# Three gated graph steps with residual add and layer normalisation

A Trainium2 kernel in raw Bass, and a series of changes to it. Each change is traced through the code, then its result is given.

The 64 batches are processed in four rounds of four slots, 512 rows to a slot, and each round has twelve frames: three gated update steps for each slot. The sync engine loads rows, moves 32×32 blocks from `hb` to `hn` and stores results, while the tensor engine forms the neighbour sums from unsplit fp32 operands and the gate products from split high and low float32r parts, all into four two-bank PSUM buffers. The scalar engine runs sigmoid, tanh, the high-part copies and the final normalisation; the vector engine does the state updates, block transposes and statistics; the gpsimd engine adds the residual and computes scale and shift. Each engine runs its own instruction list with its repeated middle part in a `Fori` loop. Counting semaphores, whose thresholds come mostly from `frames`, `moves` and `turn`, order the engines.

## The reference

~~~python
import numpy as np
import jax
import jax.numpy as jnp
def _softmax(x, axis=-1):
    return jax.nn.softmax(x, axis=axis)
def _gelu(x):
    return jax.nn.gelu(x, approximate=True)
def _silu(x):
    return jax.nn.silu(x)
def _sigmoid(x):
    return jax.nn.sigmoid(x)
def _layernorm(x, axis=-1, eps=1e-05):
    m = jnp.mean(x, axis=axis, keepdims=True)
    v = jnp.var(x, axis=axis, keepdims=True)
    return (x - m) / jnp.sqrt(v + eps)
def _scatter_add(tgt, idx, src, axis=0):
    return tgt.at[idx].add(src)
def _segment_sum(src, seg, n):
    return jax.ops.segment_sum(src, seg, n)
kernel_name = 'mk_adj_resnorm_d1_adj_r2_10e70f'
def setup_inputs(seed: int=0):
    np.random.seed(seed)
    _w = jnp.asarray
    def _rec_inputs():
        import jax
        import jax.numpy as jnp
        _gk = jax.random.key(seed)
        x = 7.22e-05 + 1 * jax.random.normal(jax.random.fold_in(_gk, 1), (64, 128, 256), jnp.float32)
        _a = jax.random.bernoulli(jax.random.fold_in(_gk, 2), 0.125, (128, 128))
        _a = jnp.logical_or(_a, jnp.swapaxes(_a, -1, -2))
        _a = jnp.logical_or(_a, jnp.eye(128, dtype=bool))
        _af = _a.astype(jnp.float32)
        _af = _af * jax.random.uniform(jax.random.fold_in(_gk, 3), (128, 128), jnp.float32, 0.05, 0.00390622)
        adj = _af
        return (x, adj)
    x, adj = _rec_inputs()
    def _L0_gnn_setup():
        import jax, jax.numpy as jnp
        import numpy as np
        B, N, D, T = (64, 128, 256, 3)
        def _lin(v, W, b):
            return jnp.einsum('...i,oi->...o', v, W) + b
        key = jax.random.key(seed)
        ks = jax.random.split(key, 12)
        s2 = 1.0 / np.sqrt(2 * D)
        s1 = 1.0 / np.sqrt(D)
        return {'x': jax.random.normal(ks[0], (B, N, D), jnp.float32), 'in_mat': jax.random.uniform(ks[1], (N, N), jnp.float32) / N, 'out_mat': jax.random.uniform(ks[2], (N, N), jnp.float32) / N, 'w3_w': jax.random.normal(ks[3], (D, 2 * D), jnp.float32) * s2, 'w3_b': jnp.zeros((D,), jnp.float32), 'u3_w': jax.random.normal(ks[4], (D, D), jnp.float32) * s1, 'u3_b': jnp.zeros((D,), jnp.float32), 'w4_w': jax.random.normal(ks[5], (D, 2 * D), jnp.float32) * s2, 'w4_b': jnp.zeros((D,), jnp.float32), 'w5_w': jax.random.normal(ks[6], (D, 2 * D), jnp.float32) * s2, 'w5_b': jnp.zeros((D,), jnp.float32), 'u5_w': jax.random.normal(ks[7], (D, D), jnp.float32) * s1, 'u5_b': jnp.zeros((D,), jnp.float32)}
    _L0_gnn_all = _L0_gnn_setup()
    _L0_gnn_in = {k: v for k, v in _L0_gnn_all.items() if k in ('w3_w', 'w3_b', 'u3_w', 'u3_b', 'w4_w', 'w4_b', 'w5_w', 'w5_b', 'u5_w', 'u5_b')}
    del _L0_gnn_all
    return {'x': x, 'adj': adj, 'L0_gnn_w3_w': _L0_gnn_in['w3_w'], 'L0_gnn_w3_b': _L0_gnn_in['w3_b'], 'L0_gnn_u3_w': _L0_gnn_in['u3_w'], 'L0_gnn_u3_b': _L0_gnn_in['u3_b'], 'L0_gnn_w4_w': _L0_gnn_in['w4_w'], 'L0_gnn_w4_b': _L0_gnn_in['w4_b'], 'L0_gnn_w5_w': _L0_gnn_in['w5_w'], 'L0_gnn_w5_b': _L0_gnn_in['w5_b'], 'L0_gnn_u5_w': _L0_gnn_in['u5_w'], 'L0_gnn_u5_b': _L0_gnn_in['u5_b']}
def reference(x, adj, L0_gnn_w3_w, L0_gnn_w3_b, L0_gnn_u3_w, L0_gnn_u3_b, L0_gnn_w4_w, L0_gnn_w4_b, L0_gnn_w5_w, L0_gnn_w5_b, L0_gnn_u5_w, L0_gnn_u5_b):
    import jax
    import jax.numpy as jnp
    def _L0_gnn_ref(x, in_mat, out_mat, w3_w, w3_b, u3_w, u3_b, w4_w, w4_b, w5_w, w5_b, u5_w, u5_b):
        import jax, jax.numpy as jnp
        import numpy as np
        B, N, D, T = (64, 128, 256, 3)
        def _lin(v, W, b):
            return jnp.einsum('...i,oi->...o', v, W) + b
        h = x
        for _ in range(T):
            a_in = jnp.einsum('nm,bmd->bnd', in_mat, h)
            a_out = jnp.einsum('nm,bmd->bnd', out_mat, h)
            av = jnp.concatenate([a_in, a_out], axis=-1)
            z = jax.nn.sigmoid(_lin(av, w3_w, w3_b) + _lin(h, u3_w, u3_b))
            r = jax.nn.sigmoid(_lin(av, w4_w, w4_b) + _lin(h, u3_w, u3_b))
            hv = jnp.tanh(_lin(av, w5_w, w5_b) + _lin(r * h, u5_w, u5_b))
            h = (1.0 - z) * h + z * hv
        return h
    x = _layernorm(x + _L0_gnn_ref(x, adj, adj, L0_gnn_w3_w, L0_gnn_w3_b, L0_gnn_u3_w, L0_gnn_u3_b, L0_gnn_w4_w, L0_gnn_w4_b, L0_gnn_w5_w, L0_gnn_w5_b, L0_gnn_u5_w, L0_gnn_u5_b), axis=-1)
    return x
_drawn_inputs = setup_inputs
def setup_inputs(seed=0):
    import zlib
    import numpy as np
    out = dict(_drawn_inputs(seed))
    spreads = {'L0_gnn_w3_b': (0.0, 0.442),
     'L0_gnn_u3_b': (0.0, 0.387),
     'L0_gnn_w4_b': (0.0, 0.8),
     'L0_gnn_w5_b': (0.0, 0.1),
     'L0_gnn_u5_b': (0.0, 0.1)}
    factors = {'L0_gnn_w4_w': 3.296}
    for name, (base, spread) in spreads.items():
        noise = np.random.default_rng([zlib.crc32(name.encode()), seed]).standard_normal(out[name].shape)
        drawn = base * np.exp(spread * noise) if base else spread * noise
        out[name] = jnp.asarray(drawn.astype(out[name].dtype))
    for name, factor in factors.items():
        out[name] = (out[name] * factor).astype(out[name].dtype)
    return out
~~~

## The kernel

This version passes the check below.

~~~python
from contextlib import ExitStack
import concourse.bass as bass
from concourse import mybir
F32 = mybir.dt.float32
F32R = mybir.dt.float32r
ALU = mybir.AluOpType
ACT = mybir.ActivationFunctionType
STEPS = 3
SLOTS = 4
P = 128
EPS = 1e-5
def build(nc, x, adj, w3_w, w3_b, u3_w, u3_b, w4_w, w4_b, w5_w, w5_b, u5_w, u5_b, out):
    B, N, D = x.shape
    ROWS = 512
    GB = ROWS // N
    C = D // P
    HB = GB // 2
    HALF = ROWS // 2
    FR = STEPS * SLOTS
    ROUNDS = B // (GB * SLOTS)
    BLK = 32
    QUADS = P // BLK
    NBLK = ROWS // BLK
    DMA = 16
    assert N == P and C == 2 and GB == 4 and ROUNDS * GB * SLOTS == B
    x_rows = x.rearrange("b n d -> n b d")
    x_blocks = x.rearrange("b n d -> (b n) d").rearrange("(k r) (c q f) -> q r c k f", r=BLK, c=C, f=BLK)
    out_rows = out.rearrange("b n d -> n b d")
    ctx = ExitStack()
    with ctx:
        def sb(name, shape, dt=F32):
            return ctx.enter_context(nc.sbuf_tensor(name, shape, dt))
        def ps(name):
            return ctx.enter_context(nc.psum_tensor(name, [P, 2, ROWS], F32))
        def sem(name):
            return ctx.enter_context(nc.semaphore(name))
        ident = sb("ident", [P, P])
        neg_half = sb("neg_half", [P, GB])
        wide = [sb(f"wide{k}", [P, C, 2 * D]) for k in range(3)]
        square = [sb(f"square{k}", [P, C, D]) for k in range(2)]
        wsum = [sb(f"wsum{k}", [P, C, D]) for k in range(3)]
        adj_in = sb("adj_in", [P, N])
        bias_rows = sb("bias_rows", [5 * C, P])
        bias_in = sb("bias_in", [P, 5, C])
        bias = sb("bias", [P, 3, C])
        wt_hi = [sb(f"wt_hi{k}", [P, C, D], F32R) for k in range(5)]
        wt_lo = [sb(f"wt_lo{k}", [P, C, D], F32R) for k in range(5)]
        adjT = sb("adjT", [P, N])
        W3, W4, W5, U3, U5 = range(5)
        BZ, BR, BV = range(3)
        xT = [sb(f"xT{q}", [P, C, ROWS]) for q in range(SLOTS)]
        hT = [sb(f"hT{q}", [P, C, ROWS]) for q in range(SLOTS)]
        hn = [sb(f"hn{q}", [P, C, GB, P]) for q in range(SLOTS)]
        stats = [sb(f"stats{q}", [P, GB, 6]) for q in range(SLOTS)]
        meanvar = [sb(f"meanvar{q}", [P, GB, 2]) for q in range(SLOTS)]
        var_eps = [sb(f"var_eps{q}", [P, GB]) for q in range(SLOTS)]
        neg_mean = [sb(f"neg_mean{q}", [P, GB]) for q in range(SLOTS)]
        rstd = [sb(f"rstd{q}", [P, GB]) for q in range(SLOTS)]
        shift = [sb(f"shift{q}", [P, GB]) for q in range(SLOTS)]
        x_in = [sb(f"x_in{k}", [P, GB, D]) for k in range(2)]
        x_blk = [sb(f"x_blk{k}", [P, C, NBLK, BLK]) for k in range(2)]
        hb = [sb(f"hb{k}", [P, C, GB, QUADS, BLK]) for k in range(2)]
        z = [sb(f"z{k}", [P, C, ROWS]) for k in range(2)]
        y = [sb(f"y{k}", [P, GB, D]) for k in range(2)]
        hT_hi = sb("hT_hi", [P, C, ROWS], F32R)
        hT_lo = sb("hT_lo", [P, C, ROWS], F32R)
        aT_hi = sb("aT_hi", [P, C, ROWS], F32R)
        aT_lo = sb("aT_lo", [P, C, ROWS], F32R)
        u_sb = sb("u_sb", [P, C, ROWS])
        rh = sb("rh", [P, C, ROWS])
        rh_hi = sb("rh_hi", [P, C, ROWS], F32R)
        rh_lo = sb("rh_lo", [P, C, ROWS], F32R)
        dz = sb("dz", [P, C, ROWS])
        ps_v, ps_uz, ps_a, ps_r = ps("ps_v"), ps("ps_uz"), ps("ps_a"), ps("ps_r")
        def f32(t):
            return t.bitcast(F32)
        def half(t, h):
            return t[:, :, h * HALF:(h + 1) * HALF]
        def by_chunk(bank):
            return bank.rearrange("p (c r) -> p c r", c=C)
        def by_batch(bank):
            return bank.rearrange("p (b d) -> p b d", b=HB)
        w_loaded = [sem(f"w_loaded{k}") for k in range(5)]
        adj_loaded, bias_loaded = sem("adj_loaded"), sem("bias_loaded")
        ident_zero, ident_ready, neg_half_ready = sem("ident_zero"), sem("ident_ready"), sem("neg_half_ready")
        adjT_ready = sem("adjT_ready")
        wsum_ready, bias_ready = sem("wsum_ready"), sem("bias_ready")
        bias_transposed, bias_copied = sem("bias_transposed"), sem("bias_copied")
        adj_transposed = sem("adj_transposed")
        wt_transposed, wt_hi_ready, wt_lo_ready = sem("wt_transposed"), sem("wt_hi_ready"), sem("wt_lo_ready")
        x_loaded = [sem(f"x_loaded{k}") for k in range(2)]
        blocks_loaded = [sem(f"blocks_loaded{k}") for k in range(2)]
        stored = [sem(f"stored{k}") for k in range(2)]
        xT_ready = [sem(f"xT_ready{q}") for q in range(SLOTS)]
        xh_ready = [sem(f"xh_ready{q}") for q in range(SLOTS)]
        moved = [sem(f"moved{q}") for q in range(SLOTS)]
        stats_ready = [sem(f"stats_ready{q}") for q in range(SLOTS)]
        meanvar_ready = [sem(f"meanvar_ready{q}") for q in range(SLOTS)]
        var_eps_ready = [sem(f"var_eps_ready{q}") for q in range(SLOTS)]
        neg_mean_ready = [sem(f"neg_mean_ready{q}") for q in range(SLOTS)]
        rstd_ready = [sem(f"rstd_ready{q}") for q in range(SLOTS)]
        shift_ready = [sem(f"shift_ready{q}") for q in range(SLOTS)]
        normed = [sem(f"normed{q}") for q in range(SLOTS)]
        hb_ready = sem("hb_ready")
        y_transposed = sem("y_transposed")
        hT_hi_ready = sem("hT_hi_ready")
        hT_lo_ready = sem("hT_lo_ready")
        a_ready = sem("a_ready")
        a_hi_ready = sem("a_hi_ready")
        a_lo_ready = sem("a_lo_ready")
        u_ready = sem("u_ready")
        u_copied = sem("u_copied")
        rpre_ready = sem("rpre_ready")
        rsum_ready = sem("rsum_ready")
        r_ready = sem("r_ready")
        zpre_ready = sem("zpre_ready")
        z_ready = sem("z_ready")
        rh_ready = sem("rh_ready")
        rh_hi_ready = sem("rh_hi_ready")
        rh_lo_ready = sem("rh_lo_ready")
        vpre_ready = sem("vpre_ready")
        v_ready = sem("v_ready")
        d_ready = sem("d_ready")
        zd_ready = sem("zd_ready")
        h_ready = sem("h_ready")
        pool_passed, dve_passed = sem("pool_passed"), sem("dve_passed")
        def frames(i, j):
            return FR * i + (j + 1)
        def moves(i, j):
            return QUADS ** 2 * DMA * (STEPS * i + j // SLOTS + 1)
        def turn(i, q):
            return SLOTS // 2 * i + (q // 2 + 1)
        def frame_before(i, j):
            return (i, j - 1) if j > 0 else (i - 1, FR - 1)
        def h_of(j):
            return xT[j] if j < SLOTS else hT[j % SLOTS]
        PREPARED = (U3, W4, W3, W5, U5)
        wt_bank = {U3: ps_r[:, 0, :], W4: ps_v[:, 0, :], W3: ps_v[:, 1, :], W5: ps_a[:, 0, :], U5: ps_a[:, 1, :]}
        adj_bank = ps_r[:, 1, 0:N]
        bias_bank = ps_r[:, 1, N:N + 5 * C]
        block = ctx.enter_context(nc.Block())
        @block.sync
        def _(sp):
            def load_blocks(i, q):
                for f in range(QUADS):
                    sp.dma_start(x_blk[q % 2][f * BLK:(f + 1) * BLK, :, :, :],
                                 x_blocks[f, :, :, bass.ds((SLOTS * i + q) * NBLK, NBLK), :])\
                      .then_inc(blocks_loaded[q % 2], DMA)
            def load_rows(i, q):
                sp.dma_start(x_in[q % 2][:, :, :],
                             x_rows[:, bass.ds((SLOTS * i + q) * GB, GB), :]).then_inc(x_loaded[q % 2], DMA)
            def load(i, q):
                oi, oq = (i, q - 2) if q >= 2 else (i - 1, q + 2)
                sp.wait_ge(xT_ready[oq], oi + 1)
                load_blocks(i, q)
                sp.wait_ge(a_ready, 2 * frames(oi, oq))
                load_rows(i, q)
            def move(i, j):
                sp.wait_ge(hb_ready, frames(i, j))
                for n in range(QUADS):
                    for f in range(QUADS):
                        sp.dma_start(hn[j % SLOTS][n * BLK:(n + 1) * BLK, :, :, f * BLK:(f + 1) * BLK],
                                     hb[j % 2][f * BLK:(f + 1) * BLK, :, :, n, :]).then_inc(moved[j % SLOTS], DMA)
            def store(i, q):
                sp.wait_ge(normed[q], GB * (i + 1))
                sp.dma_start(out_rows[:, bass.ds((SLOTS * i + q) * GB, GB), :],
                             y[q % 2][:, :, :]).then_inc(stored[q % 2], DMA)
            def frame(i, j, carry):
                if j < 2:
                    load(i, j + 2)
                if carry and 1 <= j <= SLOTS:
                    store(i - 1, j - 1)
                if carry or j > 0:
                    move(*frame_before(i, j))
            for k in range(2):
                sp.sem_inc(stored[k], DMA)
            wide_in = [w3_w, w4_w, w5_w]
            sp.dma_start(adj_in[:, :], adj).then_inc(adj_loaded, DMA)
            load_blocks(0, 0)
            load_rows(0, 0)
            for k in (W4, W3, W5):
                sp.dma_start(wide[k][:, :, :],
                             wide_in[k].rearrange("(c p) i -> p c i", p=P)).then_inc(w_loaded[k], DMA)
            load_blocks(0, 1)
            load_rows(0, 1)
            EARLY = SLOTS + 1
            for j in range(EARLY):
                frame(0, j, False)
            with sp.Fori(1, ROUNDS) as i:
                load(i, 0)
                load(i, 1)
                for j in range(EARLY, FR):
                    frame(i - 1, j, True)
                for j in range(EARLY):
                    frame(i, j, True)
            last = ROUNDS - 1
            for j in range(EARLY, FR):
                frame(last, j, True)
            for q in range(SLOTS - 1):
                store(last, q)
            for hf in range(2):
                part = slice(hf * HB, (hf + 1) * HB)
                sp.wait_ge(normed[SLOTS - 1], GB * last + HB * (hf + 1))
                sp.dma_start(out_rows[:, B - GB + hf * HB:B - GB + (hf + 1) * HB, :],
                             y[1][:, part, :]).then_inc(stored[1], DMA)
            sp.wait_ge(stored[0], DMA * (SLOTS // 2 * ROUNDS + 1))
            sp.wait_ge(stored[1], DMA * (SLOTS // 2 * ROUNDS + 2))
        @block.tensor
        def _(pe):
            def product(dst, lhs_hi, lhs_lo, rhs_hi, rhs_lo, first, last):
                nc.tensor.matmul(dst, lhs_lo, rhs_hi, start=first, stop=False, skip_group_check=True)
                nc.tensor.matmul(dst, lhs_hi, rhs_lo, start=False, stop=False, skip_group_check=True)
                return nc.tensor.matmul(dst, lhs_hi, rhs_hi, start=False, stop=last, skip_group_check=True)
            def dense(dst, k, oc, hi, lo, start, stop):
                for kc in range(C):
                    cols = slice(oc * P, (oc + 1) * P)
                    done = product(dst[:, oc, :], wt_hi[k][:, kc, cols], wt_lo[k][:, kc, cols],
                                   hi[:, kc, :], lo[:, kc, :], start and kc == 0, stop and kc == C - 1)
                return done
            def aggregate(i, j):
                q = j % SLOTS
                if j < SLOTS:
                    pe.wait_ge(x_loaded[q % 2], DMA * turn(i, q))
                else:
                    pe.wait_ge(moved[q], moves(i, j - SLOTS))
                for hf in range(2):
                    bank = by_chunk(ps_a[:, hf, :])
                    for bb in range(HB):
                        b = hf * HB + bb
                        for c in range(C):
                            h_nodes = x_in[q % 2][:, b, c * P:(c + 1) * P] if j < SLOTS else hn[q][:, c, b, :]
                            done = nc.tensor.matmul(bank[:, c, bb * N:(bb + 1) * N], h_nodes,
                                                    adjT[:, :], start=True, stop=True)
                    done.then_inc(a_ready, 1)
            def u_product(i, j):
                pe.wait_ge(hT_hi_ready, C * frames(i, j))
                pe.wait_ge(hT_lo_ready, C * frames(i, j))
                for oc in range(C):
                    dense(ps_uz, U3, oc, hT_hi, hT_lo, True, True).then_inc(u_ready, 1)
            def first_half(i, j):
                aggregate(i, j)
                pe.wait_ge(z_ready, C * frames(*frame_before(i, j)))
                u_product(i, j)
            def gate_r(i, j):
                pe.wait_ge(a_hi_ready, 2 * frames(i, j))
                pe.wait_ge(a_lo_ready, 2 * frames(i, j))
                for oc in range(C):
                    dense(ps_r, W4, oc, aT_hi, aT_lo, True, True).then_inc(rpre_ready, 1)
            def gate_z(i, j):
                for oc in range(C):
                    pe.wait_ge(u_copied, C * frames(i, j) - 1 + oc)
                    dense(ps_uz, W3, oc, aT_hi, aT_lo, False, True).then_inc(zpre_ready, 1)
            def value(i, j, carry):
                for oc in range(C):
                    if carry or j > 0:
                        pe.wait_ge(d_ready, C * frames(*frame_before(i, j)) - 1 + oc)
                    dense(ps_v, W5, oc, aT_hi, aT_lo, True, False)
            def second_half(i, j, carry):
                gate_r(i, j)
                gate_z(i, j)
                value(i, j, carry)
            def candidate(i, j):
                pe.wait_ge(rh_hi_ready, C * frames(i, j))
                pe.wait_ge(rh_lo_ready, C * frames(i, j))
                for oc in range(C):
                    dense(ps_v, U5, oc, rh_hi, rh_lo, False, True).then_inc(vpre_ready, 1)
            def transpose_weight(k):
                if k in (U3, U5):
                    pe.wait_ge(w_loaded[k], DMA)
                    src = square[k - U3]
                else:
                    pe.wait_ge(wsum_ready, (W4, W3, W5).index(k) + 1)
                    src = wsum[k]
                dst = wt_bank[k].rearrange("p (c o) -> p c o", c=C)
                for kc in range(C):
                    for oc in range(C):
                        done = nc.tensor.transpose(dst[:, kc, oc * P:(oc + 1) * P],
                                                   src[:, oc, kc * P:(kc + 1) * P], ident[:, :])
                done.then_inc(wt_transposed, 1)
            def weight_ready(k):
                pe.wait_ge(wt_hi_ready, PREPARED.index(k) + 1)
                pe.wait_ge(wt_lo_ready, PREPARED.index(k) + 1)
            def first_round():
                pe.wait_ge(ident_ready, 1)
                pe.wait_ge(adj_loaded, DMA)
                nc.tensor.transpose(adj_bank, adj_in[:, :], ident[:, :]).then_inc(adj_transposed, 1)
                transpose_weight(U3)
                pe.wait_ge(adjT_ready, 1)
                aggregate(0, 0)
                transpose_weight(W4)
                weight_ready(U3)
                u_product(0, 0)
                pe.wait_ge(bias_loaded, 5 * DMA)
                nc.tensor.transpose(bias_bank, bias_rows[:, :],
                                    ident[0:5 * C, 0:5 * C]).then_inc(bias_transposed, 1)
                transpose_weight(W3)
                weight_ready(W4)
                pe.wait_ge(bias_copied, 1)
                gate_r(0, 0)
                transpose_weight(W5)
                weight_ready(W3)
                gate_z(0, 0)
                transpose_weight(U5)
                weight_ready(W5)
                value(0, 0, False)
                weight_ready(U5)
                first_half(0, 1)
                candidate(0, 0)
                for j in range(1, FR):
                    second_half(0, j, False)
                    if j < FR - 1:
                        first_half(0, j + 1)
                        candidate(0, j)
            first_round()
            with pe.Fori(1, ROUNDS) as i:
                first_half(i, 0)
                candidate(i - 1, FR - 1)
                for j in range(FR):
                    second_half(i, j, True)
                    if j < FR - 1:
                        first_half(i, j + 1)
                        candidate(i, j)
            last, q = ROUNDS - 1, SLOTS - 1
            candidate(last, FR - 1)
            for c in range(C):
                pe.wait_ge(h_ready, C * frames(last, FR - 1) - 1 + c)
                for b in range(GB):
                    done = nc.tensor.transpose(by_batch(ps_r[:, b // HB, :])[:, b % HB, c * P:(c + 1) * P],
                                               hT[q][:, c, b * N:(b + 1) * N], ident[:, :])
                    if c == C - 1 and b % HB == HB - 1:
                        done.then_inc(y_transposed, 1)
        @block.scalar
        def _(act):
            def split_first_half(i, j):
                for hf in range(2):
                    a_high(i, j, hf)
                copy_u(i, j)
            def a_high(i, j, hf):
                act.wait_ge(a_ready, 2 * frames(i, j) - 1 + hf)
                nc.scalar.copy(half(aT_hi, hf), by_chunk(ps_a[:, hf, :])).then_inc(a_hi_ready, 1)
            def h_high(i, j, c):
                if j < SLOTS:
                    act.wait_ge(xT_ready[j], i + 1)
                else:
                    act.wait_ge(h_ready, C * frames(i, j - SLOTS) - 1 + c)
                nc.scalar.copy(hT_hi[:, c, :], h_of(j)[:, c, :]).then_inc(hT_hi_ready, 1)
            def copy_u(i, j):
                for oc in range(C):
                    act.wait_ge(u_ready, C * frames(i, j) - 1 + oc)
                    nc.scalar.copy(u_sb[:, oc, :], ps_uz[:, oc, :]).then_inc(u_copied, 1)
            def tanh_v(i, j):
                for oc in range(C):
                    act.wait_ge(vpre_ready, C * frames(i, j) - 1 + oc)
                    nc.scalar.activation(ps_v[:, oc, :], ps_v[:, oc, :], ACT.Tanh,
                                         bias=bias[:, BV, oc:oc + 1]).then_inc(v_ready, 1)
            def normalise(i, q):
                act.wait_ge(shift_ready[q], i + 1)
                act.wait_ge(stored[q % 2], DMA * turn(i, q))
                for b in range(GB):
                    nc.scalar.activation(y[q % 2][:, b, :].rearrange("p (c f) -> p c f", c=C),
                                         hn[q][:, :, b, :], ACT.Identity, bias=shift[q][:, b:b + 1],
                                         scale=rstd[q][:, b:b + 1]).then_inc(normed[q], 1)
            def frame(i, j, carry, following):
                if carry or j > 0:
                    tanh_v(*frame_before(i, j))
                if carry and j < SLOTS:
                    normalise(i - 1, j)
                for oc in range(C):
                    if following:
                        h_high(*following, oc)
                    act.wait_ge(rsum_ready, C * frames(i, j) - 1 + oc)
                    nc.scalar.activation(ps_r[:, oc, :], ps_r[:, oc, :], ACT.Sigmoid,
                                         bias=bias[:, BR, oc:oc + 1]).then_inc(r_ready, 1)
                for oc in range(C):
                    act.wait_ge(zpre_ready, C * frames(i, j) - 1 + oc)
                    if (carry or j >= 2) and oc == 0:
                        act.wait_ge(zd_ready, C * frames(i, j - 2))
                    nc.scalar.activation(z[j % 2][:, oc, :], ps_uz[:, oc, :], ACT.Sigmoid,
                                         bias=bias[:, BZ, oc:oc + 1]).then_inc(z_ready, 1)
                    act.wait_ge(rh_ready, C * frames(i, j) - 1 + oc)
                    nc.scalar.copy(rh_hi[:, oc, :], rh[:, oc, :]).then_inc(rh_hi_ready, 1)
                if following:
                    split_first_half(*following)
            def weight_high(k):
                act.wait_ge(wt_transposed, PREPARED.index(k) + 1)
                nc.scalar.copy(wt_hi[k][:, :, :], wt_bank[k].rearrange("p (c o) -> p c o", c=C))\
                  .then_inc(wt_hi_ready, 1)
            act.dma_start(square[0][:, :, :], u3_w.rearrange("(c p) i -> p c i", p=P)).then_inc(w_loaded[U3], DMA)
            act.dma_start(square[1][:, :, :], u5_w.rearrange("(c p) i -> p c i", p=P)).then_inc(w_loaded[U5], DMA)
            for n, b in enumerate((w3_b, u3_b, w4_b, w5_b, u5_b)):
                act.dma_start(bias_rows[C * n:C * (n + 1), :], b.rearrange("(c p) -> c p", p=P)).then_inc(bias_loaded, DMA)
            act.wait_ge(adj_transposed, 1)
            nc.scalar.copy(adjT[:, :], adj_bank).then_inc(adjT_ready, 1)
            weight_high(U3)
            for c in range(C):
                h_high(0, 0, c)
            for hf in range(2):
                a_high(0, 0, hf)
            weight_high(W4)
            copy_u(0, 0)
            act.wait_ge(bias_transposed, 1)
            nc.scalar.copy(bias_in[:, :, :], bias_bank.rearrange("p (n c) -> p n c", c=C)).then_inc(bias_copied, 1)
            weight_high(W3)
            weight_high(W5)
            weight_high(U5)
            act.wait_ge(bias_ready, 3)
            for j in range(FR - 1):
                frame(0, j, False, (0, j + 1))
            with act.Fori(1, ROUNDS) as i:
                frame(i - 1, FR - 1, False, (i, 0))
                for j in range(FR - 1):
                    frame(i, j, True, (i, j + 1))
            last = ROUNDS - 1
            frame(last, FR - 1, False, None)
            normalise(last, 0)
            tanh_v(last, FR - 1)
            normalise(last, 1)
            normalise(last, 2)
            q = SLOTS - 1
            act.wait_ge(stored[1], DMA * turn(last, q))
            for hf in range(2):
                act.wait_ge(shift_ready[q], last + 1 + hf)
                for b in range(hf * HB, (hf + 1) * HB):
                    nc.scalar.activation(y[1][:, b, :], by_batch(ps_r[:, hf, :])[:, b % HB, :], ACT.Identity,
                                         bias=shift[q][:, b:b + 1], scale=rstd[q][:, b:b + 1]).then_inc(normed[q], 1)
        @block.vector
        def _(dve):
            def statistics(i, q):
                dve.wait_ge(moved[q], moves(i, FR - SLOTS + q))
                for b in range(GB):
                    nc.vector.bn_stats(stats[q][:, b, :], hn[q][:, :, b, :]).then_inc(stats_ready[q], 1)
                dve.wait_ge(stats_ready[q], GB * (i + 1))
                dve.sem_inc(dve_passed, 1)
                for b in range(GB):
                    nc.vector.bn_aggr(meanvar[q][:, b, :], stats[q][:, b, :]).then_inc(meanvar_ready[q], 1)
            def transpose_x(i, q):
                dve.wait_ge(blocks_loaded[q % 2], QUADS * DMA * turn(i, q))
                nc.vector.transpose(xT[q][:, :, :].rearrange("p c r -> p (c r)"),
                                    x_blk[q % 2][:, :, :, :].rearrange("p c k f -> p (c k f)")).then_inc(xT_ready[q], 1)
            def transpose_blocks(i, j, again):
                dve.wait_ge(h_ready, C * frames(i, j))
                if again:
                    bi, bj = (i, j - 2) if j >= 2 else (i - 1, j - 2 + FR)
                    dve.wait_ge(moved[bj % SLOTS], moves(bi, bj))
                nc.vector.transpose(hb[j % 2][:, :, :, :, :].rearrange("p c b n f -> p (c b n f)"),
                                    hT[j % SLOTS][:, :, :].rearrange("p c r -> p (c r)")).then_inc(hb_ready, 1)
            def a_low(i, j, hf):
                dve.wait_ge(a_hi_ready, 2 * frames(i, j) - 1 + hf)
                nc.vector.tensor_tensor(half(aT_lo, hf), by_chunk(ps_a[:, hf, :]), f32(half(aT_hi, hf)),
                                        ALU.subtract).then_inc(a_lo_ready, 1)
            def v_minus_h(i, j, c):
                dve.wait_ge(v_ready, C * frames(i, j) - 1 + c)
                nc.vector.tensor_tensor(dz[:, c, :], ps_v[:, c, :], h_of(j)[:, c, :],
                                        ALU.subtract).then_inc(d_ready, 1)
            def times_z(i, j, c):
                dve.wait_ge(d_ready, C * frames(i, j) - 1 + c)
                nc.vector.tensor_tensor(dz[:, c, :], dz[:, c, :], z[j % 2][:, c, :],
                                        ALU.mult).then_inc(zd_ready, 1)
            def new_h(i, j, c):
                dve.wait_ge(zd_ready, C * frames(i, j) - 1 + c)
                base = h_of(j)
                if j >= FR - SLOTS:
                    base = xT[j % SLOTS]
                    dve.wait_ge(xh_ready[j % SLOTS], i + 1)
                nc.vector.tensor_tensor(hT[j % SLOTS][:, c, :], dz[:, c, :], base[:, c, :],
                                        ALU.add).then_inc(h_ready, 1)
            def add_u(i, j, c):
                dve.wait_ge(rpre_ready, C * frames(i, j) - 1 + c)
                dve.wait_ge(u_copied, C * frames(i, j) - 1 + c)
                nc.vector.tensor_tensor(ps_r[:, c, :], ps_r[:, c, :], u_sb[:, c, :],
                                        ALU.add).then_inc(rsum_ready, 1)
            def times_r(i, j, c):
                dve.wait_ge(r_ready, C * frames(i, j) - 1 + c)
                nc.vector.tensor_tensor(rh[:, c, :], ps_r[:, c, :], h_of(j)[:, c, :],
                                        ALU.mult).then_inc(rh_ready, 1)
            def rh_low(i, j, c):
                dve.wait_ge(rh_hi_ready, C * frames(i, j) - 1 + c)
                nc.vector.tensor_tensor(rh_lo[:, c, :], rh[:, c, :], f32(rh_hi[:, c, :]),
                                        ALU.subtract).then_inc(rh_lo_ready, 1)
            def h_low(i, j, c):
                dve.wait_ge(hT_hi_ready, C * frames(i, j) - 1 + c)
                nc.vector.tensor_tensor(hT_lo[:, c, :], h_of(j)[:, c, :], f32(hT_hi[:, c, :]),
                                        ALU.subtract).then_inc(hT_lo_ready, 1)
            def frame(i, j, carry, following):
                before = carry or j > 0
                if following and following[1] < SLOTS:
                    transpose_x(*following)
                if before:
                    bi, bj = frame_before(i, j)
                    v_minus_h(bi, bj, 0)
                    times_z(bi, bj, 0)
                    v_minus_h(bi, bj, 1)
                    new_h(bi, bj, 0)
                    times_z(bi, bj, 1)
                add_u(i, j, 0)
                if before:
                    new_h(bi, bj, 1)
                add_u(i, j, 1)
                for c in range(C):
                    if following:
                        h_low(*following, c)
                    times_r(i, j, c)
                rh_low(i, j, 0)
                rh_low(i, j, 1)
                if before:
                    transpose_blocks(bi, bj, carry or bj >= 2)
                if j == FR - 1:
                    statistics(i, 0)
                elif carry and j < SLOTS - 1:
                    statistics(i - 1, j + 1)
                if following:
                    for hf in range(2):
                        a_low(*following, hf)
            def sum_halves(k):
                dve.wait_ge(w_loaded[k], DMA)
                nc.vector.tensor_tensor(wsum[k][:, :, :], wide[k][:, :, 0:D], wide[k][:, :, D:2 * D],
                                        ALU.add).then_inc(wsum_ready, 1)
            def weight_low(k):
                dve.wait_ge(wt_hi_ready, PREPARED.index(k) + 1)
                nc.vector.tensor_tensor(wt_lo[k][:, :, :], wt_bank[k].rearrange("p (c o) -> p c o", c=C),
                                        f32(wt_hi[k][:, :, :]), ALU.subtract).then_inc(wt_lo_ready, 1)
            transpose_x(0, 0)
            weight_low(U3)
            for c in range(C):
                h_low(0, 0, c)
            sum_halves(W4)
            for hf in range(2):
                a_low(0, 0, hf)
            weight_low(W4)
            sum_halves(W3)
            dve.wait_ge(bias_copied, 1)
            for b, (l, r) in ((BZ, (0, 1)), (BR, (2, 1)), (BV, (3, 4))):
                nc.vector.tensor_tensor(bias[:, b, :], bias_in[:, l, :], bias_in[:, r, :],
                                        ALU.add).then_inc(bias_ready, 1)
            weight_low(W3)
            sum_halves(W5)
            weight_low(W5)
            weight_low(U5)
            for j in range(FR - 1):
                frame(0, j, False, (0, j + 1))
            with dve.Fori(1, ROUNDS) as i:
                frame(i - 1, FR - 1, True, (i, 0))
                for j in range(FR - 1):
                    frame(i, j, True, (i, j + 1))
            last = ROUNDS - 1
            frame(last, FR - 1, True, None)
            statistics(last, 1)
            v_minus_h(last, FR - 1, 0)
            times_z(last, FR - 1, 0)
            new_h(last, FR - 1, 0)
            v_minus_h(last, FR - 1, 1)
            times_z(last, FR - 1, 1)
            new_h(last, FR - 1, 1)
            statistics(last, 2)
            q = SLOTS - 1
            for hf in range(2):
                dve.wait_ge(y_transposed, hf + 1)
                for b in range(hf * HB, (hf + 1) * HB):
                    nc.vector.bn_stats(stats[q][:, b, :],
                                       by_batch(ps_r[:, hf, :])[:, b % HB, :]).then_inc(stats_ready[q], 1)
                dve.wait_ge(stats_ready[q], GB * last + HB * (hf + 1))
                for b in range(hf * HB, (hf + 1) * HB):
                    nc.vector.bn_aggr(meanvar[q][:, b, :], stats[q][:, b, :]).then_inc(meanvar_ready[q], 1)
        @block.gpsimd
        def _(pool):
            def add_x(i, q):
                pool.wait_ge(h_ready, C * frames(i, FR - 2 * SLOTS + q))
                nc.gpsimd.tensor_tensor(xT[q][:, :, :], xT[q][:, :, :], hT[q][:, :, :],
                                        ALU.add).then_inc(xh_ready[q], 1)
            def scale_and_shift(i, q, part=slice(0, GB), nth=1, in_loop=True):
                pool.wait_ge(meanvar_ready[q], GB * i + part.stop)
                if in_loop:
                    pool.sem_inc(pool_passed, 1)
                nc.gpsimd.tensor_scalar(var_eps[q][:, part], meanvar[q][:, part, 1], EPS, None,
                                        ALU.add).then_inc(var_eps_ready[q], 1)
                nc.gpsimd.tensor_scalar(neg_mean[q][:, part], meanvar[q][:, part, 0], -1.0, None,
                                        ALU.mult).then_inc(neg_mean_ready[q], 1)
                pool.wait_ge(var_eps_ready[q], i + nth)
                nc.gpsimd.tensor_tensor(rstd[q][:, part], var_eps[q][:, part], neg_half[:, part],
                                        ALU.pow).then_inc(rstd_ready[q], 1)
                pool.wait_ge(rstd_ready[q], i + nth)
                pool.wait_ge(neg_mean_ready[q], i + nth)
                nc.gpsimd.tensor_tensor(shift[q][:, part], neg_mean[q][:, part], rstd[q][:, part],
                                        ALU.mult).then_inc(shift_ready[q], 1)
            nc.gpsimd.memset(ident[:, :], 0.0).then_inc(ident_zero, 1)
            pool.wait_ge(ident_zero, 1)
            nc.gpsimd.affine_select(out=ident[:, :], in_=ident[:, :], compare_op=ALU.not_equal, fill=1.0,
                                    base=0, pattern=[[-1, P]], channel_multiplier=1).then_inc(ident_ready, 1)
            nc.gpsimd.memset(neg_half[:, :], -0.5).then_inc(neg_half_ready, 1)
            pool.wait_ge(neg_half_ready, 1)
            for q in range(SLOTS):
                add_x(0, q)
            with pool.Fori(1, ROUNDS) as i:
                for q in range(SLOTS):
                    scale_and_shift(i - 1, q)
                for q in range(SLOTS):
                    add_x(i, q)
            last = ROUNDS - 1
            for q in range(SLOTS - 1):
                scale_and_shift(last, q, in_loop=False)
            for hf in range(2):
                scale_and_shift(last, SLOTS - 1, slice(hf * HB, (hf + 1) * HB), hf + 1, in_loop=False)
_INS = ["x", "adj", "L0_gnn_w3_w", "L0_gnn_w3_b", "L0_gnn_u3_w", "L0_gnn_u3_b", "L0_gnn_w4_w", "L0_gnn_w4_b",
        "L0_gnn_w5_w", "L0_gnn_w5_b", "L0_gnn_u5_w", "L0_gnn_u5_b"]
def kernel(**inputs):
    import numpy as np
    import concourse.bacc as bacc
    from concourse.bass_utils import run_bass_kernel_spmd
    nc = bacc.Bacc("TRN2", target_bir_lowering=False, num_devices=1)
    arrays, args = {}, []
    for name in _INS:
        a = np.ascontiguousarray(inputs[name])
        arrays[f"in_{name}"] = a
        args.append(nc.dram_tensor(f"in_{name}", a.shape, mybir.dt.from_np(a.dtype), kind="ExternalInput").ap())
    args.append(nc.dram_tensor("out", inputs["x"].shape, F32, kind="ExternalOutput").ap())
    build(nc, *args)
    result = run_bass_kernel_spmd(nc, [arrays], core_ids=[0])
    return result.results[0]["out"]
~~~

## The check

Each version is built for the chip and then run in the instruction-level simulator with its race detector on. The run must end, and the outputs must be finite and agree with the reference within bounds. A version can fail by a data race (a PSUM bank conflict among them), a semaphore race, a deadlock, NaN or inf, wrong values, a read of memory that it has not written, or a refusal by the build. The simulator fills memory that was never written with NaN and refuses most reads of bytes that still belong to an earlier tile.

## Change 1, to the kernel above

~~~diff
--- before.py
+++ after.py
@@ -320,15 +320,25 @@
                     if j < FR - 1:
                         first_half(i, j + 1)
                         candidate(i, j)
-            last, q = ROUNDS - 1, SLOTS - 1
-            candidate(last, FR - 1)
-            for c in range(C):
-                pe.wait_ge(h_ready, C * frames(last, FR - 1) - 1 + c)
-                for b in range(GB):
-                    done = nc.tensor.transpose(by_batch(ps_r[:, b // HB, :])[:, b % HB, c * P:(c + 1) * P],
-                                               hT[q][:, c, b * N:(b + 1) * N], ident[:, :])
-                    if c == C - 1 and b % HB == HB - 1:
-                        done.then_inc(y_transposed, 1)
+            last = ROUNDS - 1
+            pe.wait_ge(rh_hi_ready, C * frames(last, FR - 1))
+            pe.wait_ge(rh_lo_ready, C * frames(last, FR - 1))
+            for hf in range(2):
+                for oc in range(C):
+                    cols = slice(oc * P, (oc + 1) * P)
+                    for kc in range(C):
+                        done = product(half(ps_v, hf)[:, oc, :], wt_hi[U5][:, kc, cols], wt_lo[U5][:, kc, cols],
+                                       half(rh_hi, hf)[:, kc, :], half(rh_lo, hf)[:, kc, :], False, kc == C - 1)
+                done.then_inc(vpre_ready, 1)
+            for hf in range(2):
+                pe.wait_ge(h_ready, C * frames(last, FR - 1) - 1 + hf)
+                bank = by_batch(ps_r[:, hf, :])
+                for bb in range(HB):
+                    b = hf * HB + bb
+                    for c in range(C):
+                        done = nc.tensor.transpose(bank[:, bb, c * P:(c + 1) * P],
+                                                   hT[SLOTS - 1][:, c, b * N:(b + 1) * N], ident[:, :])
+                done.then_inc(y_transposed, 1)
         @block.scalar
         def _(act):
             def split_first_half(i, j):
@@ -413,7 +423,11 @@
             last = ROUNDS - 1
             frame(last, FR - 1, False, None)
             normalise(last, 0)
-            tanh_v(last, FR - 1)
+            for hf in range(2):
+                act.wait_ge(vpre_ready, C * frames(last, FR - 1) - 1 + hf)
+                for oc in range(C):
+                    v = half(ps_v, hf)[:, oc, :]
+                    nc.scalar.activation(v, v, ACT.Tanh, bias=bias[:, BV, oc:oc + 1]).then_inc(v_ready, 1)
             normalise(last, 1)
             normalise(last, 2)
             q = SLOTS - 1
@@ -545,14 +559,16 @@
             last = ROUNDS - 1
             frame(last, FR - 1, True, None)
             statistics(last, 1)
-            v_minus_h(last, FR - 1, 0)
-            times_z(last, FR - 1, 0)
-            new_h(last, FR - 1, 0)
-            v_minus_h(last, FR - 1, 1)
-            times_z(last, FR - 1, 1)
-            new_h(last, FR - 1, 1)
+            q = SLOTS - 1
+            dve.wait_ge(xh_ready[q], ROUNDS)
+            for hf in range(2):
+                dve.wait_ge(v_ready, C * frames(last, FR - 2) + C * (hf + 1))
+                nc.vector.tensor_tensor(half(dz, hf), half(ps_v, hf), half(hT[q], hf), ALU.subtract).then_inc(d_ready, 1)
+                dve.wait_ge(d_ready, C * frames(last, FR - 1) - 1 + hf)
+                nc.vector.tensor_tensor(half(dz, hf), half(dz, hf), half(z[1], hf), ALU.mult).then_inc(zd_ready, 1)
+                dve.wait_ge(zd_ready, C * frames(last, FR - 1) - 1 + hf)
+                nc.vector.tensor_tensor(half(hT[q], hf), half(dz, hf), half(xT[q], hf), ALU.add).then_inc(h_ready, 1)
             statistics(last, 2)
-            q = SLOTS - 1
             for hf in range(2):
                 dve.wait_ge(y_transposed, hf + 1)
                 for b in range(hf * HB, (hf + 1) * HB):
~~~

The last frame's candidate products, tanh, state update and closing transposes now run by halves of the rows instead of by output chunks, on the tensor, scalar and vector engines. Two things are to be checked: whether tanh on one half of `ps_v` is kept safely apart from the products into the other half of the same banks, and whether the `v_ready` thresholds cover both chunks of each half.

`ps_v` is `[P, 2, ROWS]` in fp32, so each chunk `oc` fills one 2 KiB bank, and `half(ps_v, hf)` takes 256 columns of both banks. After half 0 the tensor engine raises `vpre_ready` from 94 to 95 and goes on to half 1, chunk 0, with no wait. The scalar engine waits for `C * frames(last, FR - 1) - 1 + hf`, which is 95 for half 0, and then runs tanh on half 0 of chunk 0. Nothing orders that read of bank 0 against the half 1 products into bank 0. The page "PSUM — Partial Sum Buffer" of the Trainium skill says that two engines in one bank and quadrant collide even on disjoint columns.

`v_ready` stands at 94 after 47 frames, and the four activations raise it to 95 through 98. The vector engine awaits 96 and 98, so both chunks of each half are covered. Yet after 96 it reads half 0 from both banks while tanh of half 1 may work in them, a second unordered pair. That pair needs two tanh activations finished, so the collision between tanh and the products comes first.

Verdict: it fails with a data race.

Result: the version failed with a data race.

~~~text
PsumBankConflict: PSUM bank conflict (core 0): Activation READ(ps_v) and the earlier PE WRITE(ps_v) both use PSUM bank 0, partitions 0-31, and nothing orders them: the earlier instruction is PE instruction #3292 and engine Activation is only synchronized with PE instructions through #3286. Two engines may not access one 2048-byte PSUM bank within the same 32-partition quadrant at the same time, reads included and whether or not their bytes overlap (here partitions 0-127 on PE and 0-127 on Activation): the bank is one single-ported RAM per partition and the hardware does not arbitrate. On trn2 the NEFF runs to completion and NRT reports TRAINIUM_NC_ERROR_TYPE_PSUM_COLLISION (NRT_EXEC_COMPLETED_WITH_ERR, code 1004), a colliding read can return corrupted data and a colliding Activation or DVE write is mostly dropped; measured for every pairing of a PE write, an Activation read or write and a DVE read or write in one block, clean across quadrants and across banks. Order the two with a semaphore wait, or put them on different banks. (neuron-cc's scheduler fences such pairs, in a pass concourse does not run; Tile serializes the accesses to each PSUM bank.)
[cut]
~~~

## Change 2, to the kernel above

~~~diff
--- before.py
+++ after.py
@@ -168,16 +168,16 @@
             def frame(i, j, carry):
                 if j < 2:
                     load(i, j + 2)
-                if carry and 1 <= j <= SLOTS:
-                    store(i - 1, j - 1)
+                if carry and j < SLOTS:
+                    store(i - 1, j)
                 if carry or j > 0:
                     move(*frame_before(i, j))
             for k in range(2):
                 sp.sem_inc(stored[k], DMA)
             wide_in = [w3_w, w4_w, w5_w]
             sp.dma_start(adj_in[:, :], adj).then_inc(adj_loaded, DMA)
+            load_rows(0, 0)
             load_blocks(0, 0)
-            load_rows(0, 0)
             for k in (W4, W3, W5):
                 sp.dma_start(wide[k][:, :, :],
                              wide_in[k].rearrange("(c p) i -> p c i", p=P)).then_inc(w_loaded[k], DMA)
~~~

The sync engine now issues each carried `store(i - 1, j)` in frame `j` rather than one frame later, and the first `load_rows(0, 0)` goes ahead of `load_blocks(0, 0)`. Two things are to be checked: whether each `normed[q]` count that `store` awaits is reachable without a `move` queued behind it, and whether `normalise` has finished reading `hn[q]` before a later `move` refills it.

In frame `(i, j)`, `j` from 0 to 3, `store(i - 1, j)` awaits `normed[j]` at `GB * i`. That count comes from `normalise(i - 1, j)`, which needs `statistics(i - 1, j)`, which awaits the move of frame `(i - 1, 8 + j)`; the `transpose_blocks` just before it awaits that same move. The sync engine issues this move one frame after `(i - 1, 8 + j)`: in round `i - 1` for `j` of 0 to 2, and in frame `(i, 0)` for 3. All stand ahead of the store. The rows that frames `(i, 0)` to `(i, 3)` aggregate come from `load(i, 0)` to `load(i, 3)`, each ahead of the stores that depend on it, and the only store that `normalise` awaits is the one two slots earlier. None of these waits depends on a move behind it.

`hn[q]` is refilled by `move(i, q)` in frame `(i, q + 1)`, after `store(i - 1, q)` in frame `(i, q)`. `GB * i` means that all four activations have finished reading `hn[q]`, so the refill cannot overtake them.

`load_rows(0, 0)` and `load_blocks(0, 0)` fill `x_in[0]` and `x_blk[0]` under separate semaphores, awaited at 16 and 64, so their order is free.

Verdict: it passes the check.

Result: the version passed the check.

## Change 3, to the kernel above

~~~diff
--- before.py
+++ after.py
@@ -413,7 +413,11 @@
             last = ROUNDS - 1
             frame(last, FR - 1, False, None)
             normalise(last, 0)
-            tanh_v(last, FR - 1)
+            for hf in range(2):
+                act.wait_ge(vpre_ready, C * frames(last, FR - 1) - 1 + hf)
+                for oc in range(C):
+                    v = half(ps_v, hf)[:, oc, :]
+                    nc.scalar.activation(v, v, ACT.Tanh, bias=bias[:, BV, oc:oc + 1]).then_inc(v_ready, 1)
             normalise(last, 1)
             normalise(last, 2)
             q = SLOTS - 1
~~~

The scalar engine's last tanh now runs over halves of the rows, both chunks per half, and increments `v_ready` after each of the four activations. Two things are to be checked: whether each `vpre_ready` wait covers both chunks of `ps_v` that the half reads, and whether the `v_ready` count `v_minus_h` awaits means all of `ps_v[:, c, :]` has been through tanh.

The tensor engine's `candidate(last, FR - 1)` still works by chunks: all 512 columns of `ps_v[:, 0, :]` in bank 0 raise `vpre_ready` to 95, then those of `ps_v[:, 1, :]` in bank 1 raise it to 96. For `hf` of 0 the scalar engine awaits `C * frames(last, FR - 1) - 1 + hf`, which is 95, and then runs tanh on half 0 of chunk 0 and, with no further wait, on half 0 of chunk 1. At 95 the products into bank 1 may still be running, so the second activation reads bank 1 while the tensor engine writes it. The page "PSUM — Partial Sum Buffer" of the Trainium skill gives this pairing in one bank and quadrant as a collision; the sums read may also be partial.

`v_ready` is 94 beforehand, and `v_minus_h` awaits 95 for chunk 0 and 96 for chunk 1. Those counts now mark only half 0 of each chunk, so the vector engine would subtract from columns 256 to 511 that tanh has not reached. It can start only once an activation has finished, whereas the unguarded activation on bank 1 is queued directly behind the first.

Verdict: it fails with a data race.

Result: the version failed with a data race.

~~~text
PsumBankConflict: PSUM bank conflict (core 0): Activation READ(ps_v) and the earlier PE WRITE(ps_v) both use PSUM bank 1, partitions 0-31, and nothing orders them: the earlier instruction is PE instruction #3286 and engine Activation is only synchronized with PE instructions through #3280. Two engines may not access one 2048-byte PSUM bank within the same 32-partition quadrant at the same time, reads included and whether or not their bytes overlap (here partitions 0-127 on PE and 0-127 on Activation): the bank is one single-ported RAM per partition and the hardware does not arbitrate. On trn2 the NEFF runs to completion and NRT reports TRAINIUM_NC_ERROR_TYPE_PSUM_COLLISION (NRT_EXEC_COMPLETED_WITH_ERR, code 1004), a colliding read can return corrupted data and a colliding Activation or DVE write is mostly dropped; measured for every pairing of a PE write, an Activation read or write and a DVE read or write in one block, clean across quadrants and across banks. Order the two with a semaphore wait, or put them on different banks. (neuron-cc's scheduler fences such pairs, in a pass concourse does not run; Tile serializes the accesses to each PSUM bank.)
[cut]
~~~

## Change 4, to the kernel above

~~~diff
--- before.py
+++ after.py
@@ -50,7 +50,7 @@
         BZ, BR, BV = range(3)
         xT = [sb(f"xT{q}", [P, C, ROWS]) for q in range(SLOTS)]
         hT = [sb(f"hT{q}", [P, C, ROWS]) for q in range(SLOTS)]
-        hn = [sb(f"hn{q}", [P, C, GB, P]) for q in range(SLOTS)]
+        hn = [sb(f"hn{q}", [P, QUADS, C, GB, BLK]) for q in range(SLOTS)]
         stats = [sb(f"stats{q}", [P, GB, 6]) for q in range(SLOTS)]
         meanvar = [sb(f"meanvar{q}", [P, GB, 2]) for q in range(SLOTS)]
         var_eps = [sb(f"var_eps{q}", [P, GB]) for q in range(SLOTS)]
@@ -59,7 +59,7 @@
         shift = [sb(f"shift{q}", [P, GB]) for q in range(SLOTS)]
         x_in = [sb(f"x_in{k}", [P, GB, D]) for k in range(2)]
         x_blk = [sb(f"x_blk{k}", [P, C, NBLK, BLK]) for k in range(2)]
-        hb = [sb(f"hb{k}", [P, C, GB, QUADS, BLK]) for k in range(2)]
+        hb = [sb(f"hb{k}", [P, QUADS, C, GB, BLK]) for k in range(2)]
         z = [sb(f"z{k}", [P, C, ROWS]) for k in range(2)]
         y = [sb(f"y{k}", [P, GB, D]) for k in range(2)]
         hT_hi = sb("hT_hi", [P, C, ROWS], F32R)
@@ -127,7 +127,7 @@
         def frames(i, j):
             return FR * i + (j + 1)
         def moves(i, j):
-            return QUADS ** 2 * DMA * (STEPS * i + j // SLOTS + 1)
+            return QUADS * DMA * (STEPS * i + j // SLOTS + 1)
         def turn(i, q):
             return SLOTS // 2 * i + (q // 2 + 1)
         def frame_before(i, j):
@@ -155,12 +155,14 @@
                 load_blocks(i, q)
                 sp.wait_ge(a_ready, 2 * frames(oi, oq))
                 load_rows(i, q)
+            def hn_dst(q, f):
+                return bass.AP(hn[q], f * 256, [[1024, 32], [32 * 1024, 4], [1, 256]])
             def move(i, j):
                 sp.wait_ge(hb_ready, frames(i, j))
-                for n in range(QUADS):
-                    for f in range(QUADS):
-                        sp.dma_start(hn[j % SLOTS][n * BLK:(n + 1) * BLK, :, :, f * BLK:(f + 1) * BLK],
-                                     hb[j % 2][f * BLK:(f + 1) * BLK, :, :, n, :]).then_inc(moved[j % SLOTS], DMA)
+                for f in range(QUADS):
+                    sp.dma_start(hn_dst(j % SLOTS, f),
+                                 hb[j % 2][f * BLK:(f + 1) * BLK, :, :, :, :].rearrange("r n c b e -> r n (c b e)"))\
+                      .then_inc(moved[j % SLOTS], DMA)
             def store(i, q):
                 sp.wait_ge(normed[q], GB * (i + 1))
                 sp.dma_start(out_rows[:, bass.ds((SLOTS * i + q) * GB, GB), :],
@@ -228,7 +230,7 @@
                     for bb in range(HB):
                         b = hf * HB + bb
                         for c in range(C):
-                            h_nodes = x_in[q % 2][:, b, c * P:(c + 1) * P] if j < SLOTS else hn[q][:, c, b, :]
+                            h_nodes = x_in[q % 2][:, b, c * P:(c + 1) * P] if j < SLOTS else hn[q][:, :, c, b, :]
                             done = nc.tensor.matmul(bank[:, c, bb * N:(bb + 1) * N], h_nodes,
                                                     adjT[:, :], start=True, stop=True)
                     done.then_inc(a_ready, 1)
@@ -413,7 +415,11 @@
             last = ROUNDS - 1
             frame(last, FR - 1, False, None)
             normalise(last, 0)
-            tanh_v(last, FR - 1)
+            for hf in range(2):
+                act.wait_ge(vpre_ready, C * frames(last, FR - 1) - 1 + hf)
+                for oc in range(C):
+                    v = half(ps_v, hf)[:, oc, :]
+                    nc.scalar.activation(v, v, ACT.Tanh, bias=bias[:, BV, oc:oc + 1]).then_inc(v_ready, 1)
             normalise(last, 1)
             normalise(last, 2)
             q = SLOTS - 1
@@ -428,7 +434,7 @@
             def statistics(i, q):
                 dve.wait_ge(moved[q], moves(i, FR - SLOTS + q))
                 for b in range(GB):
-                    nc.vector.bn_stats(stats[q][:, b, :], hn[q][:, :, b, :]).then_inc(stats_ready[q], 1)
+                    nc.vector.bn_stats(stats[q][:, b, :], hn[q][:, :, :, b, :]).then_inc(stats_ready[q], 1)
                 dve.wait_ge(stats_ready[q], GB * (i + 1))
                 dve.sem_inc(dve_passed, 1)
                 for b in range(GB):
@@ -442,8 +448,9 @@
                 if again:
                     bi, bj = (i, j - 2) if j >= 2 else (i - 1, j - 2 + FR)
                     dve.wait_ge(moved[bj % SLOTS], moves(bi, bj))
-                nc.vector.transpose(hb[j % 2][:, :, :, :, :].rearrange("p c b n f -> p (c b n f)"),
-                                    hT[j % SLOTS][:, :, :].rearrange("p c r -> p (c r)")).then_inc(hb_ready, 1)
+                nc.vector.transpose(hb[j % 2][:, :, :, :, :].rearrange("p n c b r -> p (c b) n r"),
+                                    hT[j % SLOTS][:, :, :].rearrange("p c (b n r) -> p (c b) n r", n=QUADS, r=BLK))\
+                  .then_inc(hb_ready, 1)
             def a_low(i, j, hf):
                 dve.wait_ge(a_hi_ready, 2 * frames(i, j) - 1 + hf)
                 nc.vector.tensor_tensor(half(aT_lo, hf), by_chunk(ps_a[:, hf, :]), f32(half(aT_hi, hf)),
@@ -545,14 +552,16 @@
             last = ROUNDS - 1
             frame(last, FR - 1, True, None)
             statistics(last, 1)
-            v_minus_h(last, FR - 1, 0)
-            times_z(last, FR - 1, 0)
-            new_h(last, FR - 1, 0)
-            v_minus_h(last, FR - 1, 1)
-            times_z(last, FR - 1, 1)
-            new_h(last, FR - 1, 1)
+            q = SLOTS - 1
+            dve.wait_ge(xh_ready[q], ROUNDS)
+            for hf in range(2):
+                dve.wait_ge(v_ready, C * frames(last, FR - 2) + C * (hf + 1))
+                nc.vector.tensor_tensor(half(dz, hf), half(ps_v, hf), half(hT[q], hf), ALU.subtract).then_inc(d_ready, 1)
+                dve.wait_ge(d_ready, C * frames(last, FR - 1) - 1 + hf)
+                nc.vector.tensor_tensor(half(dz, hf), half(dz, hf), half(z[1], hf), ALU.mult).then_inc(zd_ready, 1)
+                dve.wait_ge(zd_ready, C * frames(last, FR - 1) - 1 + hf)
+                nc.vector.tensor_tensor(half(hT[q], hf), half(dz, hf), half(xT[q], hf), ALU.add).then_inc(h_ready, 1)
             statistics(last, 2)
-            q = SLOTS - 1
             for hf in range(2):
                 dve.wait_ge(y_transposed, hf + 1)
                 for b in range(hf * HB, (hf + 1) * HB):
~~~

The change lays out `hn` and `hb` with quadrants outermost, moves each frame with `QUADS` DMAs through a hand-built `hn_dst`, and runs the last frame's tanh and update by row halves. Two things are to be checked: whether the access pattern in `hn_dst` reaches the intended partitions of `hn`, and whether `hn[q][:, :, b, :]` in `normalise` selects batch `b` in the new layout.

`hn` now has rows of 4 × 2 × 4 × 32 = 1024 elements, and `hn_dst` steps `[1024, 32]`, then `[32 * 1024, 4]`. The second dimension steps 32 whole rows. The Trainium skill's page "DMA: Bandwidth & Descriptors" says that such a pattern builds, but that an SBUF-side DMA takes its partition from dim 0 alone. On the chip quadrants 1 to 3 would miss their partitions.

In `normalise`, `hn[q][:, :, b, :]` now puts `b` on the axis of size `C` = 2. It selects a chunk over all batches for `b` of 0 and 1, and is out of range for 2 and 3.

The tensor block is built before the scalar block, and in `aggregate` `h_nodes` becomes `hn[q][:, :, c, b, :]` for `j >= SLOTS`. Its free part is four runs of 32 elements, 256 apart. Since 32 is not 256, the runs do not merge into one column dimension, which the stationary operand of `nc.tensor.matmul`, a [K, M] matrix, must have. `first_round` reaches this at `first_half(0, 4)`, and the build refuses the operand there.

Verdict: the build refuses it.

Result: the version was refused by the build.

~~~text
AssertionError: matmul: the stationary operand (lhsT) lowers to [[1024, 128], [256, 4], [1, 32]], which must be a [K, M] pattern with exactly one free dimension (got 3 dims including the partition dim); slice or rearrange lhsT so its free dims merge (the compiler back end: "RHS AP can only have one free dimension")
  line 316, in _: first_round()
  line 314, in first_round: first_half(0, j + 1)
  line 243, in first_half: aggregate(i, j)
  line 234, in aggregate: done = nc.tensor.matmul(bank[:, c, bb * N:(bb + 1) * N], h_nodes,
~~~
